# A change to a kernel

A Trainium2 kernel in Tile for eight cores. Each change is traced through the code before it is run; then its result is given, and at the end why.

## The inputs

From the reference program:

~~~python
kernel_name = 'mk_xattn_ffn_d1_seqx_r4_1ec210'
~~~

The reference program's inputs, by name, type and shape, before any split over the cores:

~~~text
x: bfloat16 [4, 512, 512]
ctx_512: bfloat16 [4, 1601, 128]
L0_xattn_Wq: bfloat16 [2048, 512]
L0_xattn_w_kc_q: bfloat16 [16, 128, 384]
L0_xattn_w_kc_kv: bfloat16 [16, 128, 128]
L0_xattn_W_qr: bfloat16 [16, 384, 64]
L0_xattn_W_kr: bfloat16 [16, 128, 64]
L0_xattn_Wo: bfloat16 [512, 2048]
L0_ffn_router_w: bfloat16 [512, 8]
L0_ffn_router_b: bfloat16 [8]
L0_ffn_expert_w: bfloat16 [8, 512, 512]
L0_ffn_expert_b: bfloat16 [8, 512]
L0_ffn_proj_w: bfloat16 [512, 512]
L0_ffn_proj_b: bfloat16 [512]
L0_ffn_norm_w: bfloat16 [512]
~~~

## The kernel

This version passes the check below.

~~~python
from contextlib import ExitStack
import ml_dtypes
import numpy as np
import concourse.bass as bass
from concourse import mybir
BF = mybir.dt.bfloat16
F32 = mybir.dt.float32
U32 = mybir.dt.uint32
ACT = mybir.ActivationFunctionType
ALU = mybir.AluOpType
PSUM = bass.MemoryType.PSUM
H, KD, DC, CQ, R = 16, 128, 128, 384, 64
D, L, E = 512, 1601, 8
NT = 13
LAST = L - 12 * 128
def input_shard_spec():
    return {}
def _tables():
    bf = ml_dtypes.bfloat16
    inv = (1.0 / 10000.0 ** (np.arange(0, CQ, 2, dtype=np.float32) / CQ)).astype(np.float32)
    f = np.arange(512, dtype=np.float32)[:, None] * inv[None, :]
    sin = np.repeat(np.sin(f), 2, axis=-1)
    cos = np.repeat(np.cos(f), 2, axis=-1)
    half = CQ // 2
    sgn = np.concatenate([sin[:, half:], -sin[:, :half]], axis=1)
    qt = np.stack([cos.T.reshape(128, 3, 512), sgn.T.reshape(128, 3, 512)], axis=2)
    inv = (1.0 / 10000.0 ** (np.arange(0, DC, 2, dtype=np.float32) / DC)).astype(np.float32)
    f = np.arange(NT * 128, dtype=np.float32)[:, None] * inv[None, :]
    sin = np.repeat(np.sin(f), 2, axis=-1)
    cos = np.repeat(np.cos(f), 2, axis=-1)
    ss = np.concatenate([-sin[:, : DC // 2], sin[:, DC // 2 :]], axis=1)
    head = np.stack([cos[:1536].reshape(128, 12, DC), ss[:1536].reshape(128, 12, DC)], axis=1)
    tail = np.stack([cos[1536:], ss[1536:]], axis=1)[:, :, None, :]
    kt = np.concatenate([head, tail], axis=2)
    sel = np.zeros((128, E, 128), np.float32)
    for e in range(E):
        sel[e, e, :] = 1.0
    return np.ascontiguousarray(qt).astype(bf), np.ascontiguousarray(kt).astype(bf), sel.astype(bf)
def kernel(tc, ins, outs):
    nc = tc.nc
    qt_np, kt_np, sel_np = _tables()
    qtab_d = nc.inline_tensor(qt_np, name="qtab")
    ktab_d = nc.inline_tensor(kt_np, name="ktab")
    sel_d = nc.inline_tensor(sel_np, name="bsel")
    idb_d = nc.inline_tensor(np.eye(128).astype(ml_dtypes.bfloat16), name="idb")
    idf_d = nc.inline_tensor(np.eye(128).astype(np.float32), name="idf")
    iota_d = nc.inline_tensor(np.tile(np.arange(E, dtype=np.float32), (128, 1)), name="iota")
    x_d = ins["x"][:, :, :].flatten_outer_dims()
    ctx_d = ins["ctx_512"]
    wq_d = ins["L0_xattn_Wq"]
    wkcq_d = ins["L0_xattn_w_kc_q"]
    wkckv_d = ins["L0_xattn_w_kc_kv"]
    wqr_v = ins["L0_xattn_W_qr"][:, :, :].rearrange("h (p c) r -> p h (c r)", c=3)
    wkr_d = ins["L0_xattn_W_kr"]
    wo_d = ins["L0_xattn_Wo"]
    ovw = outs[0][:, :, :].flatten_outer_dims().rearrange("(r t p) f -> t p r f", t=2, p=128)
    pid = nc.sync.partition_id()
    batch = pid // 2
    top = ExitStack()
    with top:
        const = top.enter_context(tc.tile_pool(name="const", bufs=1))
        work = top.enter_context(tc.tile_pool(name="work", bufs=2))
        pbuf = top.enter_context(tc.tile_pool(name="pbuf", bufs=2))
        ff = top.enter_context(tc.tile_pool(name="ff", bufs=1))
        at = top.enter_context(tc.tile_pool(name="at", bufs=2))
        psS = top.enter_context(tc.tile_pool(name="psS", bufs=2, space=PSUM))
        psO = top.enter_context(tc.tile_pool(name="psO", bufs=2, space=PSUM))
        phP = ExitStack()
        psP = phP.enter_context(tc.tile_pool(name="psP", bufs=2, space=PSUM))
        pp = phP.enter_context(tc.tile_pool(name="pp", bufs=1))
        pw = phP.enter_context(tc.tile_pool(name="pw", bufs=2))
        x_t = const.tile([128, 2, D], BF, name="x_t")
        nc.sync.dma_start(x_t[:], x_d[bass.ds(pid * 256, 256), :].rearrange("(t p) n -> p t n", p=128))
        idb = const.tile([128, 128], BF, name="idb_t")
        nc.sync.dma_start(idb[:], idb_d[:, :])
        wkr = pp.tile([128, H, R], BF, name="wkr")
        qtab = pp.tile([128, 3, 2, 256], BF, name="qtab_t")
        kv_raw = pp.tile([128, NT, DC], BF, name="kv_raw")
        ktab = pp.tile([128, 2, NT, DC], BF, name="ktab_t")
        wqT, wkcq, wqr, wqrR = {}, {}, {}, {}
        def load_q(g):
            wqT[g] = pp.tile([128, 4, 512], BF, name="wqT", bufs=3)
            nc.sync.dma_start_transpose(wqT[g][:], wq_d[g * 512 : (g + 1) * 512, :])
            wkcq[g] = pp.tile([128, 4, CQ], BF, name="wkcq", bufs=3)
            nc.sync.dma_start(wkcq[g][:], wkcq_d[g * 4 : g * 4 + 4, :, :].rearrange("h k q -> k h q"))
        def load_r(g):
            wqr[g] = pp.tile([128, 4, 3 * R], BF, name="wqr", bufs=3)
            nc.sync.dma_start(wqr[g][:], wqr_v[:, 4 * g : 4 * g + 4, :])
        def rot(g):
            wqrR[g] = pp.tile([128, 4, 3 * R], BF, name="wqrR", bufs=3)
            src = wqr_v[:, 4 * g : 4 * g + 4, :]
            nc.sync.dma_start(wqrR[g][0:64], src[64:128])
            nc.sync.dma_start(wqrR[g][64:128], src[0:64])
        load_q(0)
        nc.sync.dma_start(qtab[:], qtab_d[:, :, :, bass.ds((pid % 2) * 256, 256)])
        nc.sync.dma_start(
            kv_raw[:, 0:12, :], ctx_d[bass.ds(batch, 1), 0:1536, :].rearrange("b (p t) d -> p (b t) d", p=128)
        )
        nc.sync.dma_start(kv_raw[0:LAST, 12, :], ctx_d[bass.ds(batch, 1), 1536:L, :].rearrange("b l d -> (b l) d"))
        nc.sync.dma_start(ktab[:], ktab_d[:, :, :, :])
        nc.sync.dma_start(wkr[:], wkr_d[:, :, :].rearrange("h d r -> d h r"))
        load_r(0)
        rot(0)
        for g in range(1, 3):
            load_q(g)
            load_r(g)
            rot(g)
        wkvT = const.tile([128, H * KD], BF, name="wkvT")
        nc.sync.dma_start_transpose(wkvT[:], wkckv_d[:, :, :].flatten_outer_dims())
        load_q(3)
        load_r(3)
        rot(3)
        woT = const.tile([128, H, D], BF, name="woT")
        for g in range(4):
            nc.sync.dma_start_transpose(woT[:, 4 * g : 4 * g + 4, :], wo_d[:, g * 512 : g * 512 + 512])
        ew = ff.tile([128, E, 4, D], BF, name="ew")
        for e in range(E):
            nc.sync.dma_start(ew[:, e], ins["L0_ffn_expert_w"][e, :, :].rearrange("(c p) f -> p c f", p=128))
        pwt = ff.tile([128, 4, D], BF, name="pwt")
        nc.sync.dma_start(pwt[:], ins["L0_ffn_proj_w"][:, :].rearrange("(c p) f -> p c f", p=128))
        sel = ff.tile([128, E, 128], BF, name="sel")
        nc.sync.dma_start(sel[:], sel_d[:, :, :])
        eb = ff.tile([128, D], BF, name="eb")
        nc.gpsimd.memset(eb[:], 0.0)
        nc.sync.dma_start(eb[0:E], ins["L0_ffn_expert_b"][:, :])
        rwb = ff.tile([128, 4, E], BF, name="rwb")
        nc.sync.dma_start(rwb[:], ins["L0_ffn_router_w"][:, :].rearrange("(c p) e -> p c e", p=128))
        rbb = ff.tile([128, E], BF, name="rbb")
        nc.sync.dma_start(rbb[:], ins["L0_ffn_router_b"][:].unsqueeze(0).broadcast_to([128, E]))
        prb = ff.tile([128, D], BF, name="prb")
        nc.sync.dma_start(prb[:], ins["L0_ffn_proj_b"][:].unsqueeze(0).broadcast_to([128, D]))
        nwb = ff.tile([128, D], BF, name="nwb")
        nc.sync.dma_start(nwb[:], ins["L0_ffn_norm_w"][:].unsqueeze(0).broadcast_to([128, D]))
        idf = ff.tile([128, 128], F32, name="idf_t")
        nc.sync.dma_start(idf[:], idf_d[:, :])
        iota = ff.tile([128, E], F32, name="iota_t")
        nc.sync.dma_start(iota[:], iota_d[:, :])
        neghalf = const.tile([128, 2], F32, name="neghalf")
        nc.gpsimd.memset(neghalf[:], -0.5)
        econst = const.tile([128, 1], F32, name="econst")
        nc.gpsimd.memset(econst[:], float(np.e))
        warm = const.tile([128, 1], F32, name="warm")
        nc.scalar.activation(warm[:], neghalf[:, 0:1], ACT.Exp)
        def rstd_of(var_ap, eps, n, tag):
            ve = work.tile([128, n], F32, name=tag + "_ve")
            nc.vector.tensor_scalar(ve[:], var_ap, eps, None, ALU.add)
            rs = work.tile([128, n], F32, name=tag + "_rs")
            nc.gpsimd.tensor_tensor(rs[:], ve[:], neghalf[:, 0:n], ALU.pow)
            return rs
        xn = pp.tile([128, 2, D], BF, name="xn")
        mv = work.tile([128, 2, 2], F32, name="mv1")
        for t in range(2):
            st = work.tile([128, 6], F32, name="st1")
            nc.vector.bn_stats(st[:], x_t[:, t, :])
            nc.vector.bn_aggr(mv[:, t, :], st[:])
        xnT = pp.tile([128, 4, 256], BF, name="xnT")
        for t in range(2):
            rs1 = rstd_of(mv[:, t, 1:2], 1e-5, 1, f"ln1{t}")
            nc.vector.tensor_scalar(xn[:, t, :], x_t[:, t, :], mv[:, t, 0:1], rs1[:], ALU.subtract, ALU.mult)
            pxt = psO.tile([128, 4, 128], BF, name="pxt", tag="O")
            for cc in range(4):
                nc.tensor.transpose(pxt[:, cc, :], xn[:, t, cc * 128 : cc * 128 + 128], idb[:])
            dst = xnT[:, :, t * 128 : t * 128 + 128]
            if t == 0:
                nc.scalar.copy(dst, pxt[:])
            else:
                nc.vector.tensor_copy(dst, pxt[:])
        kv = const.tile([128, NT, 130], BF, name="kv")
        nc.gpsimd.memset(kv[:, :, 128:130], 1.0)
        kvT = const.tile([128, NT * 128], BF, name="kvT")
        wkrT = pp.tile([128, 8, 128], BF, name="wkrT")
        def kv_rope():
            ra = pp.tile([128, NT, DC], BF, name="ra")
            rb = pp.tile([128, NT, DC], BF, name="rb")
            for p, t0, t1 in ((128, 0, 8), (128, 8, 12), (LAST, 12, 13)):
                s = (slice(0, p), slice(t0, t1))
                eng = nc.vector if t1 < 12 else nc.gpsimd
                eng.tensor_tensor(ra[s], kv_raw[s], ktab[0:p, 0, t0:t1, :], ALU.mult)
                eng.tensor_tensor(
                    rb[0:p, t0:t1, 0:64], kv_raw[0:p, t0:t1, 64:128], ktab[0:p, 1, t0:t1, 0:64], ALU.mult
                )
                eng.tensor_tensor(
                    rb[0:p, t0:t1, 64:128], kv_raw[0:p, t0:t1, 0:64], ktab[0:p, 1, t0:t1, 64:128], ALU.mult
                )
                eng.tensor_tensor(kv[0:p, t0:t1, 0:128], ra[s], rb[s], ALU.add)
        def kv_tr():
            for t0, t1 in ((0, 8), (8, 13)):
                pk = psO.tile([128, 1024], BF, name="pk", tag="O")
                n = 0
                for t in range(t0, t1):
                    p = 128 if t < 12 else LAST
                    nc.tensor.transpose(pk[:, n : n + p], kv[0:p, t, 0:128], idb[0:p, 0:p])
                    n += p
                nc.scalar.copy(kvT[:, t0 * 128 : t0 * 128 + n], pk[:, 0:n])
        def wkr_prep():
            pk = psO.tile([128, 1024], BF, name="pk", tag="O")
            for j in range(8):
                nc.tensor.transpose(
                    pk[:, j * 128 : j * 128 + 128], wkr[:, 2 * j : 2 * j + 2, :].rearrange("p a b -> p (a b)"), idb[:]
                )
            nc.scalar.copy(wkrT[:].rearrange("p a b -> p (a b)"), pk[:])
        qa = [const.tile([128, 2, 4, 128], BF, name=f"qa{g}") for g in range(4)]
        qTs, rps, qbs = {}, {}, {}
        def pbank(n):
            return psP.tile([128, n, 256], F32, name="pq", tag="P")
        def stage1(g):
            qTs[g] = pw.tile([128, 4, 256], BF, name="qT")
            for i0 in range(0, 4, 2):
                pq = pbank(2)
                for i in range(2):
                    for cc in range(4):
                        nc.tensor.matmul(
                            pq[:, i, :],
                            wqT[g][:, cc, (i0 + i) * 128 : (i0 + i) * 128 + 128],
                            xnT[:, cc, :],
                            start=cc == 0,
                            stop=cc == 3,
                        )
                if g == 0 or i0 == 0:
                    nc.scalar.copy(qTs[g][:, i0 : i0 + 2], pq[:])
                else:
                    nc.vector.tensor_copy(qTs[g][:, i0 : i0 + 2], pq[:])
                yield
        def stage2(g):
            rps[g] = [pw.tile([128, 2, 4, 256], BF, name="rp", bufs=5) for _ in range(3)]
            for i0 in range(0, 4, 2):
                for c in range(3):
                    pb = pbank(2)
                    for i in range(2):
                        nc.tensor.matmul(
                            pb[:, i, :], wkcq[g][:, i0 + i, c::3], qTs[g][:, i0 + i, :], start=True, stop=True
                        )
                    qb = pw.tile([128, 2, 256], BF, name="qb", bufs=3)
                    if g == 1 and c == 1:
                        nc.vector.tensor_copy(qb[:], pb[:])
                    else:
                        nc.scalar.copy(qb[:], pb[:])
                    nc.vector.tensor_tensor(
                        rps[g][c][:, :, i0 : i0 + 2],
                        qb[:].unsqueeze(1).broadcast_to([128, 2, 2, 256]),
                        qtab[:, c].unsqueeze(2).broadcast_to([128, 2, 2, 256]),
                        ALU.mult,
                    )
                    yield
        def stage3(g):
            pr = pbank(2)
            for j in range(2):
                n = 0
                for c in range(3):
                    for w, wt in enumerate((wqr, wqrR)):
                        for s in range(2):
                            nc.tensor.matmul(
                                pr[64 * s : 64 * s + 64, j, :],
                                wt[g][:, 2 * j + s, c * R : c * R + R],
                                rps[g][c][:, w, 2 * j + s, :],
                                start=n == 0,
                                stop=n == 5,
                                tile_position=(0, 64 * s),
                            )
                        n += 1
            qr = pw.tile([128, 2, 256], BF, name="qr")
            nc.vector.tensor_copy(qr[:], pr[:])
            yield
            pa = [pbank(2) for _ in range(2)]
            for j in range(2):
                for s in range(2):
                    nc.tensor.matmul(
                        pa[s][:, j, :],
                        wkrT[64 * s : 64 * s + 64, 2 * g + j, :],
                        qr[64 * s : 64 * s + 64, j, :],
                        start=True,
                        stop=True,
                    )
            for s in range(2):
                dst = qa[g][:, :, s : s + 3 : 2, :].rearrange("p t h q -> p h t q")
                src = pa[s][:].rearrange("p h (t q) -> p h t q", t=2)
                if s == 0:
                    nc.scalar.copy(dst, src)
                else:
                    nc.vector.tensor_copy(dst, src)
            yield
        ao = [None, None]
        UNITS = [(0, 0), (1, 0), (0, 1), (1, 1), (0, 2), (0, 3), (1, 2), (1, 3)]
        lTs = {}
        def scores(u):
            t, g = UNITS[u]
            mov = qa[g][:, t].rearrange("p h q -> p (h q)")
            P = pbuf.tile([128, NT, 512], BF, name="P")
            for gi in range(7):
                S = psS.tile([128, 2, 512], F32, name="S", tag="S")
                if gi < 6:
                    for k in range(2):
                        lt = 2 * gi + k
                        nc.tensor.matmul(S[:, k, :], kvT[:, lt * 128 : lt * 128 + 128], mov, start=True, stop=True)
                    nc.scalar.activation(P[:, 2 * gi : 2 * gi + 2, :], S[:], ACT.Exp)
                else:
                    nc.tensor.matmul(S[0:LAST, 0, :], kvT[:, 1536:L], mov, start=True, stop=True)
                    nc.scalar.activation(P[0:LAST, 12, :], S[0:LAST, 0, :], ACT.Exp)
                yield P
        def pv(u, P):
            t, g = UNITS[u]
            ctxn = at.tile([128, 4, 128], BF, name="ctxn")
            n = 0
            for jj in range(2):
                O = psO.tile([128, 2, 129], F32, name="O", tag="O")
                for s in range(2):
                    i = 2 * jj + s
                    for lt in range(NT):
                        p = 128 if lt < 12 else LAST
                        nc.tensor.matmul(
                            O[:, s, :],
                            P[0:p, lt, i * 128 : i * 128 + 128],
                            kv[0:p, lt, 0:129],
                            start=lt == 0,
                            stop=lt == NT - 1,
                        )
                        n += 1
                        if n % 9 == 0:
                            yield
                rz = at.tile([128, 2], F32, name="rz")
                nc.vector.reciprocal(rz[:], O[:, :, 128])
                nc.vector.tensor_tensor(
                    ctxn[:, 2 * jj : 2 * jj + 2, :],
                    O[:, :, 0:128],
                    rz[:].unsqueeze(2).broadcast_to([128, 2, 128]),
                    ALU.mult,
                )
            yield
            pt = psO.tile([128, 512], BF, name="pt", tag="O")
            for i in range(4):
                nc.tensor.transpose(pt[:, i * 128 : i * 128 + 128], ctxn[:, i, :], idb[:])
            cT = at.tile([128, 4, 128], BF, name="cT")
            nc.vector.tensor_copy(cT[:].rearrange("p a b -> p (a b)"), pt[:])
            yield
            pl = psO.tile([128, 4, 128], F32, name="pl", tag="O")
            for i in range(4):
                h = 4 * g + i
                nc.tensor.matmul(pl[:, i, :], wkvT[:, h * 128 : h * 128 + 128], cT[:, i, :], start=True, stop=True)
            lT = at.tile([128, 4, 128], BF, name="lT", bufs=8)
            nc.vector.tensor_copy(lT[:], pl[:])
            lTs[u] = lT
            yield
        wo_done = [0, 0]
        def wo(u):
            t, g = UNITS[u]
            for i in range(4):
                h = 4 * g + i
                nc.tensor.matmul(ao[t][:], lTs[u][:, i, :], woT[:, h, :], start=wo_done[t] == 0, stop=wo_done[t] == 15)
                wo_done[t] += 1
            if wo_done[t] == 16:
                ffn_pre(t)
        st_ = {}
        def ffn_pre(t):
            x1 = aw.tile([128, D], F32, name="x1")
            nc.vector.tensor_tensor(x1[:], ao[t][:], x_t[:, t, :], ALU.add)
            st = work.tile([128, 6], F32, name="st2")
            nc.vector.bn_stats(st[:], x1[:])
            mv2 = work.tile([128, 2], F32, name="mv2")
            nc.vector.bn_aggr(mv2[:], st[:])
            rs = rstd_of(mv2[:, 1:2], 1e-5, 1, "ln2")
            xn2 = aw.tile([128, D], F32, name="xn2")
            nc.vector.tensor_scalar(xn2[:], x1[:], mv2[:, 0:1], rs[:], ALU.subtract, ALU.mult)
            ptf = psO.tile([128, 4, 128], F32, name="ptf", tag="O")
            for c in range(4):
                nc.tensor.transpose(ptf[:, c, :], xn2[:, c * 128 : c * 128 + 128], idf[:])
            x2T = aw.tile([128, 4, 128], BF, name="x2T")
            nc.vector.tensor_copy(x2T[:], ptf[:])
            x2Tf = aw.tile([128, 4, 128], F32, name="x2Tf")
            nc.scalar.copy(x2Tf[:], ptf[:])
            xn2b = aw.tile([128, D], F32, name="xn2b")
            nc.gpsimd.tensor_tensor(xn2b[:], xn2[:], prb[:], ALU.add)
            plg = psO.tile([128, E], F32, name="plg", tag="O")
            for c in range(4):
                nc.tensor.matmul(plg[:], x2Tf[:, c, :], rwf[:, c, :], start=c == 0, stop=c == 3)
            lg = work.tile([128, E], F32, name="lg")
            nc.vector.tensor_tensor(lg[:], plg[:], rbb[:], ALU.add)
            m8 = work.tile([128, 8], F32, name="m8")
            nc.vector.max(m8[:], lg[:])
            i8 = work.tile([128, 8], U32, name="i8")
            nc.vector.max_index(i8[:], m8[:], lg[:])
            dd = work.tile([128, 1], F32, name="dd")
            nc.vector.tensor_tensor(dd[:], m8[:, 1:2], m8[:, 0:1], ALU.subtract)
            ed = work.tile([128, 1], F32, name="ed")
            nc.gpsimd.tensor_tensor(ed[:], econst[:], dd[:], ALU.pow)
            i8f = work.tile([128, 2], F32, name="i8f")
            nc.vector.tensor_copy(i8f[:], i8[:, 0:2])
            w = work.tile([128, 2], F32, name="w12")
            ds = work.tile([128, 1], F32, name="ds")
            nc.vector.tensor_scalar(ds[:], ed[:], 1.0, None, ALU.add)
            nc.vector.reciprocal(w[:, 0:1], ds[:])
            nc.vector.tensor_tensor(w[:, 1:2], ed[:], w[:, 0:1], ALU.mult)
            fw = work.tile([128, E], F32, name="fw")
            fw2 = work.tile([128, E], F32, name="fw2")
            nc.vector.tensor_scalar(fw[:], iota[:], i8f[:, 0:1], w[:, 0:1], ALU.is_equal, ALU.mult)
            nc.vector.tensor_scalar(fw2[:], iota[:], i8f[:, 1:2], w[:, 1:2], ALU.is_equal, ALU.mult)
            nc.vector.tensor_tensor(fw[:], fw[:], fw2[:], ALU.add)
            st_[t] = (x1, xn2b, x2T, fw)
        def ffn_main(t):
            x1, xn2b, x2T, fw = st_[t]
            acc = None
            for e0 in range(0, E, 2):
                ph = psS.tile([128, 2, D], F32, name="ph", tag="S")
                for k in range(2):
                    e = e0 + k
                    for c in range(4):
                        nc.tensor.matmul(ph[:, k, :], x2T[:, c, :], ew[:, e, c, :], start=c == 0, stop=False)
                    nc.tensor.matmul(ph[:, k, :], sel[:, e, :], eb[:], start=False, stop=True)
                sl = aw.tile([128, 2, D], BF, name="sl")
                nc.scalar.activation(sl[:], ph[:], ACT.Silu)
                for k in range(2):
                    e = e0 + k
                    nacc = aw.tile([128, D], F32 if e < E - 1 else BF, name="accf" if e < E - 1 else "accb")
                    if acc is None:
                        nc.vector.tensor_scalar(nacc[:], sl[:, k], fw[:, e : e + 1], None, ALU.mult)
                    else:
                        nc.vector.scalar_tensor_tensor(
                            nacc[:], sl[:, k], fw[:, e : e + 1], acc[:], ALU.mult, ALU.add
                        )
                    acc = nacc
            ptc = psO.tile([128, 512], BF, name="ptc", tag="O")
            for c in range(4):
                nc.tensor.transpose(ptc[:, c * 128 : c * 128 + 128], acc[:, c * 128 : c * 128 + 128], idb[:])
            cbT = aw.tile([128, 4, 128], BF, name="cbT")
            nc.vector.tensor_copy(cbT[:].rearrange("p a b -> p (a b)"), ptc[:])
            po = psO.tile([128, D], F32, name="po", tag="O")
            for c in range(4):
                nc.tensor.matmul(po[:], cbT[:, c, :], pwt[:, c, :], start=c == 0, stop=c == 3)
            y = aw.tile([128, D], F32, name="y")
            nc.vector.tensor_tensor(y[:], po[:], xn2b[:], ALU.add)
            sq = aw.tile([128, D], BF, name="sq")
            ss = work.tile([128, 1], F32, name="ss")
            nc.scalar.activation(sq[:], y[:], ACT.Square, accum_out=ss[:])
            ms = work.tile([128, 1], F32, name="ms")
            nc.vector.tensor_scalar(ms[:], ss[:], 1.0 / D, 1e-6, ALU.mult, ALU.add)
            rr = work.tile([128, 1], F32, name="rr")
            nc.gpsimd.tensor_tensor(rr[:], ms[:], neghalf[:, 0:1], ALU.pow)
            yw = aw.tile([128, D], F32, name="yw")
            nc.gpsimd.tensor_tensor(yw[:], y[:], nwb[:], ALU.mult)
            mine = aw.tile([128, D], BF, name="mine")
            nc.vector.scalar_tensor_tensor(mine[:], yw[:], rr[:], x1[:], ALU.mult, ALU.add)
            every = aw.tile([128, 8, D], BF, name=f"every{t}", bufs=1)
            with tc.collective(replica_groups=[list(range(8))], shared_outs=[every[:]], sems=1) as cc:
                (recv,) = cc.sems
                inc = cc.remote_dma_broadcast_einops(every[:], mine[:], remote_sem=recv, repeat="R p f -> S p R f")
                cc.wait_inc(recv, inc, acquire=[every[:]])
            nc.sync.dma_start(ovw[t], every[:])
        def drain(*gens):
            for gen in gens:
                for _ in gen:
                    pass
        drain(stage1(0))
        kv_rope()
        drain(stage2(0))
        wkr_prep()
        kv_tr()
        drain(stage3(0))
        def qpieces():
            for g in range(1, 4):
                yield from stage1(g)
                yield from stage2(g)
                yield from stage3(g)
        def attention():
            tails = iter(())
            for u in range(8):
                for P in scores(u):
                    next(tails, None)
                    yield u
                drain(tails)
                tails = pv(u, P)
            drain(tails)
            yield 8
        qs = qpieces()
        pending = []
        wo_next = 0
        open_p = True
        for u in attention():
            if open_p:
                try:
                    next(qs)
                except StopIteration:
                    open_p = False
                    phP.close()
                    psA = top.enter_context(tc.tile_pool(name="psA", bufs=1, space=PSUM, reuse_waits="tile"))
                    ao = [psA.tile([128, 512], F32, name=f"ao{t}") for t in range(2)]
                    aw = top.enter_context(tc.tile_pool(name="aw", bufs=2, reuse_waits="tile"))
                    rwf = aw.tile([128, 4, E], F32, name="rwf", bufs=1)
                    nc.gpsimd.tensor_copy(rwf[:], rwb[:])
            elif wo_next in lTs:
                wo(wo_next)
                wo_next += 1
        while wo_next < 8:
            wo(wo_next)
            wo_next += 1
        ffn_main(0)
        ffn_main(1)
~~~

## The check

Each version is built for the chip and then run in the instruction-level simulator with its race detector on. The run must end, and the outputs must be finite and agree with the reference within bounds. A version can fail by a data race, a semaphore race, a deadlock, NaN or inf, wrong values, a read of memory that it has not written, or a refusal by the build. The simulator fills memory that was never written with NaN and refuses most reads of bytes that still belong to an earlier tile. Tile gives a tile its slot at its first write; tiles of one tag take their slots in the order in which the code first writes them, while other ready work may be reordered; a deadlock over slots is found when the kernel is built.

## Change 1, to the kernel above

~~~diff
--- before.py
+++ after.py
@@ -280,7 +280,7 @@
                     nc.vector.tensor_copy(dst, src)
             yield
         ao = [None, None]
-        UNITS = [(0, 0), (1, 0), (0, 1), (1, 1), (0, 2), (0, 3), (1, 2), (1, 3)]
+        UNITS = [(0, 0), (1, 0), (0, 1), (0, 2), (0, 3), (1, 1), (1, 2), (1, 3)]
         lTs = {}
         def scores(u):
             t, g = UNITS[u]
@@ -398,18 +398,27 @@
         def ffn_main(t):
             x1, xn2b, x2T, fw = st_[t]
             acc = None
-            for e0 in range(0, E, 2):
+            last = t == 1
+            ptc = psO.tile([128, 4, 128], F32, name="ptc", tag="O")
+            steps = [(0, 2), (2, 2), (4, 2), (6, 1), (7, 1)] if last else [(0, 2), (2, 2), (4, 2), (6, 2)]
+            if last:
+                dg = aw.tile([128, 128], BF, name="dg", bufs=1)
+                nc.vector.tensor_scalar(dg[:], idb[:], fw[:, 7:8], None, ALU.mult)
+            for e0, ne in steps:
                 ph = psS.tile([128, 2, D], F32, name="ph", tag="S")
-                for k in range(2):
+                for k in range(ne):
                     e = e0 + k
                     for c in range(4):
                         nc.tensor.matmul(ph[:, k, :], x2T[:, c, :], ew[:, e, c, :], start=c == 0, stop=False)
                     nc.tensor.matmul(ph[:, k, :], sel[:, e, :], eb[:], start=False, stop=True)
                 sl = aw.tile([128, 2, D], BF, name="sl")
-                nc.scalar.activation(sl[:], ph[:], ACT.Silu)
-                for k in range(2):
+                nc.scalar.activation(sl[:, 0:ne], ph[:, 0:ne], ACT.Silu)
+                for k in range(ne):
                     e = e0 + k
-                    nacc = aw.tile([128, D], F32 if e < E - 1 else BF, name="accf" if e < E - 1 else "accb")
+                    end = 6 if last else 7
+                    if e > end:
+                        break
+                    nacc = aw.tile([128, D], F32 if e < end else BF, name="accf" if e < end else "accb")
                     if acc is None:
                         nc.vector.tensor_scalar(nacc[:], sl[:, k], fw[:, e : e + 1], None, ALU.mult)
                     else:
@@ -417,11 +426,19 @@
                             nacc[:], sl[:, k], fw[:, e : e + 1], acc[:], ALU.mult, ALU.add
                         )
                     acc = nacc
-            ptc = psO.tile([128, 512], BF, name="ptc", tag="O")
             for c in range(4):
-                nc.tensor.transpose(ptc[:, c * 128 : c * 128 + 128], acc[:, c * 128 : c * 128 + 128], idb[:])
+                cs = slice(c * 128, c * 128 + 128)
+                if last:
+                    nc.tensor.matmul(ptc[:, c, :], acc[:, cs], idb[:], start=True, stop=False)
+                    nc.tensor.matmul(ptc[:, c, :], sl[:, 0, cs], dg[:], start=False, stop=True)
+                else:
+                    nc.tensor.matmul(ptc[:, c, :], acc[:, cs], idb[:], start=True, stop=True)
             cbT = aw.tile([128, 4, 128], BF, name="cbT")
-            nc.vector.tensor_copy(cbT[:].rearrange("p a b -> p (a b)"), ptc[:])
+            if last:
+                nc.scalar.copy(cbT[:, 0:2], ptc[:, 0:2])
+                nc.vector.tensor_copy(cbT[:, 2:4], ptc[:, 2:4])
+            else:
+                nc.vector.tensor_copy(cbT[:], ptc[:])
             po = psO.tile([128, D], F32, name="po", tag="O")
             for c in range(4):
                 nc.tensor.matmul(po[:], cbT[:, c, :], pwt[:, c, :], start=c == 0, stop=c == 3)
@@ -435,7 +452,7 @@
             rr = work.tile([128, 1], F32, name="rr")
             nc.gpsimd.tensor_tensor(rr[:], ms[:], neghalf[:, 0:1], ALU.pow)
             yw = aw.tile([128, D], F32, name="yw")
-            nc.gpsimd.tensor_tensor(yw[:], y[:], nwb[:], ALU.mult)
+            nc.vector.tensor_tensor(yw[:], y[:], nwb[:], ALU.mult)
             mine = aw.tile([128, D], BF, name="mine")
             nc.vector.scalar_tensor_tensor(mine[:], yw[:], rr[:], x1[:], ALU.mult, ALU.add)
             every = aw.tile([128, 8, D], BF, name=f"every{t}", bufs=1)
@@ -473,8 +490,11 @@
         pending = []
         wo_next = 0
         open_p = True
+        due = 0.0
         for u in attention():
-            if open_p:
+            due += 1.2
+            while open_p and due >= 1:
+                due -= 1
                 try:
                     next(qs)
                 except StopIteration:
@@ -485,6 +505,8 @@
                     aw = top.enter_context(tc.tile_pool(name="aw", bufs=2, reuse_waits="tile"))
                     rwf = aw.tile([128, 4, E], F32, name="rwf", bufs=1)
                     nc.gpsimd.tensor_copy(rwf[:], rwb[:])
+            if open_p:
+                pass
             elif wo_next in lTs:
                 wo(wo_next)
                 wo_next += 1
~~~

### Trace

1. Hunks in order.
 - `UNITS`: order of the eight (t, g) units; affects `qa[g]` reads, `lTs` and `wo_done`.
 - `ffn_main`: `ptc` becomes F32 `[128, 4, 128]`, tag "O", with its `tile()` call moved up. `steps` replaces the pair loop, and a new tile `dg` appears in `aw`.
 - Inner loop: `ne`, the `end` bound, the `break`, and the place where `accb` is chosen.
 - Combine: transposes become matmuls against `idb`, plus an accumulating matmul against `dg` when `last`; the `cbT` evacuation is split over ScalarE and VectorE.
 - `yw`: GpSimd to VectorE.
 - Driver: `due` pacing of `qs`, and `wo` allowed in the iteration that closes `phP`.

2. Is each `qa[g]` written before `scores` reads it? `stage1` yields 2 times, `stage2` 6, `stage3` 2, so each g takes 10 calls of `next(qs)`. `qa[1]` is complete by call 10, `qa[2]` by 20, `qa[3]` by 30, and call 31 raises StopIteration. Each unit yields 7 times. After n yields about floor(1.2n) calls have been made.
 - Unit 2 = (0,1) starts after n=14: 16 calls against 10 needed.
 - Unit 3 = (0,2) starts after n=21: 25 against 20.
 - Unit 4 = (0,3) starts after n=28, when 31 calls have been reached.
 Float rounding of repeated 1.2 can move a call by one yield where 1.2n is whole (n=5, 10, ..., 25). The margins of 6, 5 and two yields absorb that. No `qa` is read unwritten.

3. Does the loop stop cleanly? Call 31 comes at n=26 (1.2·26 = 31.2), inside unit 3. `open_p = False` ends `while open_p and due >= 1`. `phP.close()` follows the last `stage3(3)` copy. PSUM: `psS` 2×2 banks, `psO` 2 and `psP` 2 make 8; `psA` then takes 2 banks in place of `psP`. The `if open_p: pass` / `elif` pair lets `wo(0)` run at n=26, after `ao`, `aw` and `rwf` exist.

4. Are `lTs` and `ffn_pre` in order? `pv` yields five times in its 52 matmuls (n=9, 18, 27, 36, 45) and three times afterwards, eight in all. Seven are consumed during the next unit's scores and the eighth in `drain(tails)`. So `lTs[0]` exists after n=14, `lTs[1]` after 21, `lTs[2]` after 28, `lTs[3]` after 35, `lTs[4]` after 42.
 `wo` runs at n=26, 27, 29, 36, 43 for units 0 to 4. Units 0, 2, 3, 4 have t=0, so `wo_done[0]` reaches 16 at n=43 and `ffn_pre(0)` is traced there. Unit 5 goes at n=50 and unit 6 at n=57 (`yield 8`). Unit 7 goes in the closing `while`, where `wo_done[1]` reaches 16 and `ffn_pre(1)` runs. Both `st_[t]` exist before `ffn_main`. `lT` has `bufs=8` for eight units.

5. Can `ffn_pre(0)` at n=43 starve tag "O"? At that point `pv(5)` has issued 9 matmuls into its first `O`, one slot held. `ptf` takes the other; its two readers depend only on `ptf`. `plg` follows when a slot frees, and its inputs are `x2Tf` and `rwf`. If it had to wait for `O`, the remaining `O` matmuls need only `P` and `kv`, neither of which depends on `plg`. No cycle closes.

6. `ptc = psO.tile(...)` before the loop: does it hold a slot early? The slot is given at first write, which is `nc.tensor.matmul(ptc[:, c, :], acc[:, cs], ...)` after the loop. No other tag "O" tile is written between the call and that line. Size is 4·128·4 = 2048 bytes, exactly one bank.

7. Expert loop with `last`. Steps (0,2), (2,2), (4,2) write e=0..5 into `accf`. Step (6,1) has e=6, equal to `end`, so `accb` in BF16. Step (7,1) writes `ph[:, 0]`, the activation fills `sl[:, 0:1]`, then `e > end` breaks. After the loop `acc` is the BF16 sum of experts 0..6, and `sl[:, 0]` is expert 7. `sl[:, 1]` of that tile is unwritten, and the later read is `sl[:, 0, cs]` only. For t=0, `end` is 7, the break never fires, and `acc` is BF16 at e=7.

8. Is the arithmetic the same? `acc[:, cs].T @ idb` is the transpose. `sl[:, 0, cs].T @ dg` with `dg` = diag(fw[:, 7]) gives element [f, q] = sl[q, f]·fw[q, 7], the missing term. Operands are BF16, the output F32 PSUM, each 128×128. `dg` rounds the weight to BF16, an error of the size already present in `sl` and `accb`. `dg` reads `idb` and an F32 pointer scalar, both SBUF, starting at partition 0.

9. Can a start in one column block spoil another's group? The Trainium skill's PSUM page says a first matmul clears the written bits of the whole bank across its quadrants. In code order c=0 start, c=0 accumulate, c=1 start: block 0 is finished when its bits are cleared, and its data stays.
 Could the c=1 start be hoisted, since `acc` is ready before the last `sl`? That would turn c=0's second matmul into an overwrite. Tile tracks accesses by bank within a tensor and holds two TensorE instructions on one bank in queue order. No row tiles are involved, as every K is 128, and matmuls complete in program order according to the TensorE page of the Trainium skill. The hoist is excluded.

10. `nc.scalar.copy(cbT[:, 0:2], ptc[:, 0:2])` and `nc.vector.tensor_copy(cbT[:, 2:4], ptc[:, 2:4])` read one bank from two engines. The PSUM page makes even two reads a collision if they overlap in time. Tile serializes any same-bank pair of two engines inside one tensor, so the two copies cannot overlap. The `cbT` halves are disjoint, and `po` waits for both through `cbT`.

11. `yw` on VectorE: `y` F32 and `nwb` BF16, both SBUF from partition 0, so no quadrant mismatch. The next reader, `mine`, is on the same engine and Tile inserts the needed wait.

12. Space: `dg` adds 256 bytes to `aw`, which takes the region freed by `pp` and `pw`; `aw` sums to roughly 60 KB there against some 88 KB. `fw`, `x1`, `xn2b` and `x2T` have two buffers for two t, so `ffn_main(1)` finds its own.

13. Weighing: no read precedes its write, no slot cycle appears, and the combine is algebraically unchanged. The riskiest access is the accumulating `ptc` pair across four blocks of one bank, closed by the order of `start=True` then `start=False` per c, kept by same-bank queue order. Next is the split evacuation, closed by bank serialization. The forecast is a pass.

Verdict before the run: it passes the check (chance of passing: 86 in 100).

### Result

The version passed the check.

## Why change 1 passed

A near version read memory that it had not written, or went out of bounds:

~~~text
concourse.bass_interp.WorkerFailure: Worker process crashed during simulation: 1 (exit code 1), 2 (exit code 1), 3 (exit code 1), 4 (exit code 1), 5 (exit code 1), 6 (exit code 1), 7 (exit code 1), 8 (exit code 1)
Worker 1 raised RuntimeError: Attempt to read data for sbuf tensor qa3_254 (id: 58) accessed memory that's uninitialized
(The other workers' errors are in this exception's `raised`, and on stderr.)
~~~

From that version to this one:

~~~diff
--- before.py
+++ after.py
@@ -491,6 +491,9 @@
         wo_next = 0
         open_p = True
+        due = 0.0
         for u in attention():
-            if open_p:
+            due += 1.2
+            while open_p and due >= 1:
+                due -= 1
                 try:
                     next(qs)
@@ -503,4 +506,6 @@
                     rwf = aw.tile([128, 4, E], F32, name="rwf", bufs=1)
                     nc.gpsimd.tensor_copy(rwf[:], rwb[:])
+            if open_p:
+                pass
             elif wo_next in lTs:
                 wo(wo_next)
~~~

The change could most easily have broken at `qa[3]`. The new `UNITS` moves (0, 3) from index 5 to index 4, so its scores begin after 28 yields instead of 35. Each g takes 10 calls of `next(qs)` (2 + 6 + 2), so the copies in `stage3(3)` that complete `qa[3]` are issued in call 30.

The near version made one call per yield. Unit 4's first two `scores` matmuls were therefore issued after 28 calls, and its next two after 29, all before those copies. Its message names `qa3_254` as uninitialized; the instruction is not named, but only the `mov` of units 4 and 7 reads `qa[3]`, and unit 7 begins after 49 yields, so the read is unit 4's. Tile orders a read after writes already traced, so a write issued later gives it nothing to wait for.

Here `due += 1.2` with `while open_p and due >= 1` gives 30 calls by about n=25 and the closing call 31 at n=26, two yields before unit 4. Units 2 and 3 start with 16 calls against 10 needed and 25 against 20. In the passing kernel the old order protected the pacing of one call per yield: (0, 3) came after 35 yields. The deciding rule comes from the code and the near version's message: the writes must be issued before the read in code order.

The trace in hindsight. Step 2 decided it: it counted 10 calls per g and compared the calls made with those needed at the start of units 2, 3 and 4, the last of which is where the near version failed. Recounted: 16 against 10, 25 against 20, and 31 against 30 by n=26. Step 13 names the `ptc` pair as the riskiest access, while the near version shows the `qa[3]` pacing to be the tighter point. The simulator pass agrees with the closings for the `ptc` groups, the "O" slots and the space; it settles nothing about bank timing on a chip.

To carry over. When a change reorders the consumers of tiles that an interleaved generator produces, count the producer calls issued before each consumer's first read, under the pacing that the driver loop really uses.
